# A change to a kernel

A Trainium2 kernel in raw Bass. Each change is traced through the code before it is run; then its result is given, and at the end why.

## The inputs

The reference program's inputs, by name, type and shape:

~~~text
x: float32 [4, 512, 128]
ctx_1024: float32 [4, 154, 128]
mask_Bx1xSxS2_ik1: int32 [4, 1, 512, 154]
L0_attn_Wk: float32 [128, 128]
L0_attn_Wq: float32 [128, 128]
L0_attn_Wv: float32 [128, 128]
L0_xattn_wq: float32 [128, 128]
L0_xattn_bq: float32 [128]
L0_xattn_wk: float32 [128, 128]
L0_xattn_bk: float32 [128]
L0_xattn_wv: float32 [128, 128]
L0_xattn_bv: float32 [128]
L0_xattn_wo: float32 [128, 128]
L0_xattn_bo: float32 [128]
L0_ffn_Wq: float32 [128, 128]
L0_ffn_bq: float32 [128]
L0_ffn_Wk: float32 [128, 128]
L0_ffn_bk: float32 [128]
L0_ffn_Wv: float32 [128, 128]
L0_ffn_bv: float32 [128]
L0_ffn_Wo: float32 [128, 128]
L0_ffn_bo: float32 [128]
L0_ffn_Wg: float32 [128, 8]
L0_ffn_bg: float32 [8]
L0_ffn_W1: float32 [8, 128, 512]
L0_ffn_b1: float32 [8, 512]
L0_ffn_W2: float32 [8, 512, 128]
L0_ffn_b2: float32 [8, 128]
L0_ffn_g1: float32 [128]
L0_ffn_be1: float32 [128]
L0_ffn_g2: float32 [128]
L0_ffn_be2: float32 [128]
~~~

## The kernel

This version passes the check below. Parts that the changes do not touch are left out, as marked.

~~~python
from contextlib import ExitStack
import numpy as np
import concourse.bass as bass
from concourse import mybir
F32 = mybir.dt.float32
F32R = mybir.dt.float32r
BF16 = mybir.dt.bfloat16
I32 = mybir.dt.int32
ALU = mybir.AluOpType
ACT = mybir.ActivationFunctionType
AX = mybir.AxisListType
P = 128
B = 4
S = 512
T = S // P
D = 128
H = 16
DH = D // H
HG = 4
G = H // HG
BLK = P // HG
KC = 154
KT0 = KC - P
NE = 8
# ... lines 25 to 28 left out
NEG = -1e30
# ... lines 30 to 32 left out
NROWS = 6
COL_FBQR, COL_FBKR = NROWS, NROWS + 1
VEC_XBV, VEC_XBO, VEC_FBV, VEC_FBO, VEC_G2, VEC_BE2, VEC_G1, VEC_BE1 = range(8)
def shape_constants():
    eye = np.eye(P, dtype=np.float32)
    tri = np.where(np.arange(P)[None, :] > np.arange(P)[:, None], np.float32(NEG), np.float32(0))
    sel = np.zeros((4, P, G, P), np.float32)
    for which, slots in enumerate(((1, 2), (3,), (1, 3), (2,))):
        for g in range(G):
            for hh in range(HG):
                for j in slots:
                    for d in range(DH):
                        sel[which, (HG * g + hh) * DH + d, g, BLK * hh + DH * j + d] = 1
    rep = np.zeros((P, P), np.float32)
    for hh in range(HG):
        for k in range(KT0):
            rep[k, BLK * hh + k] = 1
    rot = np.zeros((P, P), np.float32)
    half = DH // 2
    for h in range(H):
        for d in range(half):
            rot[h * DH + half + d, h * DH + d] = -1
            rot[h * DH + d, h * DH + half + d] = 1
    inv = (1.0 / np.power(np.float32(10000.0), np.arange(0, DH, 2, dtype=np.float32) / np.float32(DH))).astype(np.float32)
    freqs = np.arange(S, dtype=np.float32)[:, None] * inv[None, :]
    emb = np.concatenate([freqs, freqs], axis=-1).astype(np.float32)
    cos = np.tile(np.cos(emb).T, (H, 1)).astype(np.float32)
    sin = np.tile(np.sin(emb).T, (H, 1)).astype(np.float32)
    misc = np.zeros((P, MISC), np.float32)
    misc[:, 0:T] = -0.5
    misc[::BLK, 4] = 1.0
    misc[:, 8:8 + T * NE] = np.tile(NE - np.arange(NE), T)[None, :]
# ... lines 65 to 72 stand in the diff
    def inc(self, ins):
        self.n += 1
        return ins.then_inc(self.sem, 1)
    def wait(self):
        if self.n:
            self.eng.wait_ge(self.sem, self.n)
H_BANKS, Y_BANK = (6, 5), 7
# ... lines 80 to 90 left out
NT = (2 * S + NE * (P - 1)) // P
YG = 4
NG = -(-NT // YG)
WP = 2 * FF + FC
WSLOTS = 5
# ... lines 96 to 101 stand in the diff
GATE_AT = ((1, 2), (3, 4), (5, 6), (7, 8), (9, 10), (11, 12), (13,), (14,), (15,), (), (16, 17), (18, 19), (20, 21),
           (22, 23), (24,), ())
MOE_GAPS = (("w0", 0), ("w1", 0), ("w2", 0), ("w3", 1), ("w4", 1), ("w5a", 1), ("w5b", 1), ("w6", 0),
            ("o0", 1), ("o1", 1), ("o2", 1), ("o3", 1),
# ... lines 106 to 109 left out
X_GAPS = tuple(X_GAP_AT.values())
LAST_GAPS = ("ta", "tb", "tc", "td", "te", "tf") + X_GAPS
ONE_H_BANK = ("o0", "o1", "o2", "o3", "x0", "x1", "x2", "xq")
def gap_tiles(label):
    n = 0
    for name, count in MOE_GAPS:
        if name == label:
            return range(n, n + count)
        n += count
    assert label == "all" and n == NT, (label, n)
    return range(NT)
def gap_downs(label):
    if label == "all":
        return range(NT)
    done = 0
    for name, count in MOE_GAPS:
        n = gap_tiles(name).stop
        upto = n if name in MOE_FLUSH else max(n - 1, done)
        if name == label:
            return range(done, upto)
        done = upto
def gap_groups(label):
    return [i // YG for i in gap_downs(label) if i % YG == YG - 1 or i == NT - 1]
def h_bank(p, i):
    for label in ONE_H_BANK:
# ... lines 135 to 143 left out
TILES_BEFORE_F = gap_tiles("o3").stop
# ... lines 145 to 150 left out
def build(nc, x, ctx_in, mask, w, consts, experts_in, xs_dram, ys_dram, out):
    stack = ExitStack()
    with stack:
        def sb(name, shape, dt=F32):
            return stack.enter_context(nc.sbuf_tensor(name, shape, dt))
        def sem(name):
            return stack.enter_context(nc.semaphore(name))
        eye = sb("eye", [P, P])
# ... lines 159 to 163 left out
        cos = sb("cos", [P, S])
        sin = sb("sin", [P, S])
        misc = sb("misc", [P, MISC])
# ... lines 167 to 214 left out
        khi = sb("khi", [P, S], F32R)
        klo = sb("klo", [P, S], F32R)
        qhi = sb("qhi", [P, S], F32R)
        qlo = sb("qlo", [P, S], F32R)
        kst = sb("kst", [P, G, S], F32R)
        qst = sb("qst", [P, G, S], F32R)
        q2st = sb("q2st", [P, G, S], F32R)
        nm = sb("nm", [P, T, G, P], F32R)
        px = sb("px", [P, 2, HG, S])
        pa, pTa = px[:, 0], px[:, 1]
        rope_t, rope_f = px[:, 0], px[:, 1, 0:2]
        rep, rot = px[:, 1, 0, 0:P], px[:, 1, 0, P:2 * P]
        tri, rows = px[:, 1, 1, 0:P], px[0:NROWS, 1, 1, P:2 * P]
        lt = px[:, 1, 2, 0:P]
        ot = sb("ot", [P, G, S])
        sel = ot[:].rearrange("p w (g q) -> p w g q", g=G)
        rs = sb("rs", [P, T, H])
        on = sb("on", [P, T, D])
        onT = sb("onT", [P, S])
# ... lines 234 to 236 left out
        xn = sb("xn", [P, 2, T, D])
        x1T = sb("x1T", [P, S])
# ... lines 239 to 246 left out
        first = sb("first", [P, NE])
        reached = sb("reached", [P, NT, NE - 1])
        eid_f = sb("eid_f", [P, NT])
        eid = sb("eid", [P, 2, NT], I32)
# ... lines 251 to 260 stand in the diff
        banks = stack.enter_context(nc.psum_tensor("banks", [P, 8, 512], F32))
        bank = [banks[:, i, :] for i in range(8)]
        k = {name: sem(name) for name in (
            "front_loaded", "loaded", "casts", "zeroed", "rows_turned", "bias_cols", "rot_cols", "setup_done",
            "x_loaded", "ctx_loaded", "mask_loaded", "xs_zeroed",
            "ln_var0", "ln_var1", "ln_var2", "ln_var3", "ln_var4",
            "ln_rstd0", "ln_rstd1", "ln_rstd2", "ln_rstd3", "ln_rstd4",
            "ln_hat0", "ln_hat1", "ln_hat2", "ln_hat3",
# ... lines 269 to 272 left out
            "x_kst_mm", "x_ktail", "x_kbd_act", "x_kbd_dve", "x_qproj", "x_qhi", "x_qlo", "x_qst_mm", "x_qst",
            "x_s1", "x_max", "x_q2_mm", "x_q2_act", "x_q2_dve", "x_s2", "x_exp", "x_st", "x_expt", "x_av", "x_ot",
            "o_turned", "on_ready", "on_turned", "onT_ready", "o_proj", "x2b_ready", "hat3b_ready",
            "f_proj", "f_vp", "f_rope", "f_full", "f_hi", "f_lo", "f_v", "f_st_mm", "f_qst0", "f_st", "f_s1", "f_max",
            "f_q2_mm", "f_q2", "f_s2", "f_exp", "f_av", "f_ot", "f_ot3",
# ... lines 278 to 283 stand in the diff
        w_in = [sem(f"w_in{i}") for i in range(WSLOTS)]
        b2_in = [sem(f"b2_in{i}") for i in range(2)]
        y_kept = [sem(f"y_kept{i}") for i in range(2)]
        y_back = [sem(f"y_back{t}") for t in range(T)]
        block = stack.enter_context(nc.Block())
# ... lines 289 to 293 left out
        XQ_BANKS = (1, 2, 4, 5)
# ... lines 295 to 305 left out
        def _(sp):
            front_loads = [
                (eye[:], consts["eye"]), (tri, consts["tri"]), (misc[:], consts["misc"]),
                (wa[:, 0, :], w["L0_attn_Wk"]), (wa[:, 1, :], w["L0_attn_Wq"]), (wa[:, 2, :], w["L0_attn_Wv"]),
            ]
            loads = [
                (sel, consts["sel"].rearrange("w p g q -> p w g q")),
                (rep, consts["rep"]), (rot, consts["rot"]), (lt, consts["lt"]),
                (cos[:], consts["cos"]), (sin[:], consts["sin"]),
# ... lines 315 to 329 left out
            def load_x(b):
                sp.dma_start(xin[:], x[b].rearrange("(t p) d -> p t d", p=P)).then_inc(k["x_loaded"], 16)
            def load_ctx(b):
                sp.dma_start(ctx[:, 0, :], ctx_in[b, 0:P, :]).then_inc(k["ctx_loaded"], 16)
                sp.dma_start(ctx[0:KT0, 1, :], ctx_in[b, P:KC, :]).then_inc(k["ctx_loaded"], 16)
            def load_mask(b):
                sp.dma_start(msk[:], mask[b, 0].rearrange("(t p) k -> p t k", p=P)).then_inc(k["mask_loaded"], 16)
            def load_batch(b):
                if b < B:
                    sp.wait_ge(k["a_done"], b)
                    load_x(b)
                    sp.wait_ge(k["c_turned"], b)
                    load_ctx(b)
                    sp.wait_ge(k["mb_ready"], b)
                    load_mask(b)
            def load_expert(p, i):
# ... lines 346 to 352 stand in the diff
                             experts_in[bass.DynSlice(e, 1)].rearrange("e p c -> (e p) c")).then_inc(w_in[n % WSLOTS], 16)
                g = NG * p + i // YG
                if g >= 2:
                    sp.wait_ge(k["y_out"], g - 1)
                sp.dma_start(b2r[:, YG * (g % 2) + i % YG, :],
                             w["L0_ffn_b2"][bass.DynSlice(e, 1)].rearrange("e d -> (e d)").partition_broadcast(P),
                             ).then_inc(b2_in[g % 2], 16)
            def load_tokens(p, g):
                rows_in = xs_dram[S * g:min(S * (g + 1), NT * P)]
                if p:
                    for i in range(2):
                        sp.wait_ge(y_kept[i], 16 * (NG // 2) * p)
                if g >= 2:
                    sp.wait_ge(xs_in[g - 2], 16 * (p + 1))
                sp.dma_start(xs[:, YG * g:min(YG * (g + 1), NT), :],
                             rows_in.rearrange("(j s) d -> s j d", s=P)).then_inc(xs_in[g], 16)
            def keep_y(p, g):
                n = NG * p + g
                if p:
                    for t in range(T):
                        sp.wait_ge(y_back[t], 16 * 2 * p)
                sp.wait_ge(k["y_out"], n + 1)
                rows_out = ys_dram[S * g:min(S * (g + 1), NT * P)]
                sp.dma_start(rows_out.rearrange("(j s) d -> s j d", s=P),
                             ysb[:, n % 2, 0:min(YG, NT - YG * g), :]).then_inc(y_kept[n % 2], 16)
            load_x(0)
            for dst, src in front_loads:
                sp.dma_start(dst, src).then_inc(k["front_loaded"], 16)
            for dst, src in loads:
                sp.dma_start(dst, src).then_inc(k["loaded"], 16)
            load_ctx(0)
            load_mask(0)
            sp.wait_ge(k["zeroed"], 3)
            sp.dma_start(xs_dram.rearrange("(p a) d -> p (a d)", p=P),
                         nm[:].bitcast(F32).rearrange("p t g q -> p (t g q)")[:, 0:NT * P]).then_inc(k["xs_zeroed"], 16)
# ... lines 388 to 399 stand in the diff
                    load_expert(p, i)
                    done = i - WSLOTS + 1
                    if done % YG == 0:
                        keep_y(p, done // YG - 1)
                    if p and i == OUT_AFTER + (YG if p == B - 1 else 0):
                        sp.wait_ge(k["out_ready"], p)
                        sp.dma_start(out[p - 1].rearrange("(t p) d -> p t d", p=P), outb).then_inc(k["out_stored"], 16)
                load_batch(p + 3)
                for g in range((NT - WSLOTS) // YG, NG):
                    keep_y(p, g)
            sp.wait_ge(k["out_ready"], B)
            sp.dma_start(out[B - 1].rearrange("(t p) d -> p t d", p=P), outb).then_inc(k["out_stored"], 16)
            sp.wait_ge(k["out_stored"], 16 * B)
        @block.gpsimd
        def _(pool):
# ... lines 415 to 419 left out
            pool.memset(euler[:], float(np.e)).then_inc(k["zeroed"], 1)
# ... lines 421 to 428 left out
            def tail(p):
                n = p + 1
                if n < B:
                    rstd_of(1, n)
                    pool.tensor_tensor(xab[:], xa[:], bc(VEC_XBO), ALU.add).then_inc(k["xab_ready"], 1)
                if p >= 0:
                    rstd_of(3, p)
            def send_tokens(p):
                pool.wait_ge(k["g_slots"], p + 1)
                pool.wait_ge(k["ln_hat3"], T * (p + 1))
                if p:
                    for g in range(NG):
                        pool.wait_ge(xs_in[g], 16 * p)
                else:
                    pool.wait_ge(k["xs_zeroed"], 16)
                for j in range(2 * T):
                    pool.indirect_dma_start(xs_dram, bass.IndirectOffsetOnAxis(slot[:, p % 2, j:j + 1], 0),
                                            xn[:, p % 2, j % T, :], None).then_inc(k["xs_sent"], 16)
            def fetch_tokens(p):
                for i in range(2):
                    pool.wait_ge(y_kept[i], 16 * (NG // 2) * (p + 1))
                if p:
                    pool.wait_ge(k["out_stored"], 16 * p)
                for t in range(T):
                    for j in range(2):
                        at = slot[:, p % 2, T * j + t:T * j + t + 1]
# ... lines 455 to 461 stand in the diff
                pool.tensor_tensor(xn[:, p % 2], xn[:, p % 2], bc(VEC_BE1), ALU.add).then_inc(k["x1_ready"], 1)
            def gate_exp(p):
                pool.wait_ge(k["g_shift"], p + 1)
                pool.tensor_tensor(gs[:, 6, :], euler[:], gs[:, 5, :], ALU.pow).then_inc(k["g_exp"], 1)
            def end(p):
# ... lines 467 to 469 left out
                pool.tensor_tensor(outb, outb, x2b[:, p % 2], ALU.add).then_inc(k["out_ready"], 1)
# ... lines 471 to 473 left out
            def cross(n):
                p = n - 1
                if p >= 0:
                    gate_exp(p)
                    send_tokens(p)
# ... lines 479 to 484 left out
                pool.tensor_tensor(hat3[:], hat3[:], bc(VEC_FBO), ALU.add).then_inc(k["hat3b_ready"], 1)
# ... lines 486 to 488 left out
                pool.tensor_tensor(x2b[:, n % 2], x2[:], bc(VEC_BE2), ALU.add).then_inc(k["x2b_ready"], 1)
                if p >= 0:
                    affine_rows(p)
            rstd_of(0, 0)
            pool.wait_ge(k["loaded"], 16 * N_LOADS)
            tail(-1)
            for n in range(B):
# ... lines 496 to 504 stand in the diff
        @block.scalar
        def _(act):
# ... lines 507 to 513 stand in the diff
                        act.wait_ge(k["y_part"], n - 1)
                    for c in range(FC):
# ... lines 516 to 526 stand in the diff
                    act.wait_ge(k["f_av"], T * G * n - 1)
                for t in range(T):
                    act.wait_ge(k["a_max"], T * n + max(t, 1) + 1)
                    width = (t + 1) * P
                    act.activation(pa[:, t, 0:width], a_scores(t), ACT.Exp, bias=nmas[:, t:t + 1],
                                   scale=SCALE_A, accum_out=rsa[:, t:t + 1]).then_inc(k["a_probs"], 1)
            def a_probs_turned(n):
                if n:
                    act.wait_ge(k["f_av"], T * G * n)
                for t in range(T):
                    act.wait_ge(k["a_turned"], T * n + max(t, 1) + 1)
                    act.activation(pTa[:, t, 0:(t + 1) * P], a_scores(t), ACT.Copy).then_inc(k["a_probsT"], 1)
            def tail(p):
# ... lines 540 to 544 left out
                if ahead:
                    gelus(p - 1, "ta")
                if ahead:
                    gelus(p - 1, "tb")
                if after:
                    act.wait_ge(k["on_turned"], 2 * p + 2)
                    act.activation(onT[:], bank[4], ACT.Copy).then_inc(k["onT_ready"], 1)
                if ahead:
                    act.wait_ge(k["c_turned"], n + 1)
                    act.activation(ctxT[:], bank[0][:, 0:KC], ACT.Copy).then_inc(k["ctxT_ready"], 1)
                    act.wait_ge(k["m_turned"], n + 1)
                    act.activation(mT[:], bank[2].bitcast(BF16)[:, 0:S], ACT.Copy).then_inc(k["mT_ready"], 1)
                    act.activation(mTt[0:KT0, :], bank[2].bitcast(BF16)[0:KT0, S:2 * S], ACT.Copy).then_inc(k["mT_ready"], 1)
# ... lines 558 to 565 left out
                if ahead:
# ... lines 567 to 571 left out
                    act.activation(hatT[:], bank[4], ACT.Copy).then_inc(k["ln_T1"], 1)
                if ahead:
                    gelus(p - 1, "te")
                if ahead:
                    act.wait_ge(k["x_qproj"], n + 1)
                    act.activation(qhi[:], bank[0], ACT.Identity, bias=cols[:, ROW_XBQ:ROW_XBQ + 1]).then_inc(k["x_qhi"], 1)
# ... lines 578 to 583 left out
                if ahead:
                    for g in (0, 2):
                        act.wait_ge(k["x_qst_mm"], G * n + g + 1)
                        act.activation(qst[:, g, :], bank[XQ_BANKS[g]], ACT.Copy).then_inc(k["x_qst"], 1)
            def cross(n):
# ... lines 589 to 592 left out
                act.activation(q2st[:, 0, :], bank[XQ2_BANKS[0]], ACT.Copy).then_inc(k["x_q2_act"], 1)
# ... lines 594 to 606 left out
                act.activation(onT[:], bank[0], ACT.Copy).then_inc(k["onT_ready"], 1)
# ... lines 608 to 612 left out
                act.activation(hatT[:], bank[0], ACT.Copy).then_inc(k["ln_T2"], 1)
# ... lines 614 to 616 left out
                act.activation(qhi[:], rope_f[:, 0, :], ACT.Copy).then_inc(k["f_hi"], 1)
                gelus(p, "w5b")
                act.wait_ge(k["f_full"], 2 * n + 2)
                act.activation(khi[:], rope_f[:, 1, :], ACT.Copy).then_inc(k["f_hi"], 1)
                gelus(p, "w6")
                act.wait_ge(k["f_st_mm"], 2 * G * n + 2)
                act.activation(kst[:, 0, :], bank[ST_BANKS[1]], ACT.Identity, bias=ones_row).then_inc(k["f_st"], 1)
            def self_attention(b):
                def copy_stacks(g):
                    act.wait_ge(k["f_st_mm"], 2 * (G * b + g) + 1)
                    act.activation(qst[:, g, :], bank[ST_BANKS[2 * g]], ACT.Copy).then_inc(k["f_st"], 1)
                    act.wait_ge(k["f_st_mm"], 2 * (G * b + g) + 2)
                    act.activation(kst[:, g, :], bank[ST_BANKS[2 * g + 1]], ACT.Identity, bias=ones_row).then_inc(k["f_st"], 1)
                def copy_q2(g):
                    act.wait_ge(k["f_q2_mm"], G * b + g + 1)
                    act.activation(q2st[:, g, :], bank[q2_bank(g)], ACT.Copy).then_inc(k["f_q2"], 1)
                gelus(b - 1, "o0")
                gelus(b - 1, "o1")
                copy_stacks(1)
                copy_stacks(2)
                gelus(b - 1, "o2")
                gelus(b - 1, "o3")
                copy_q2(0)
                copy_stacks(3)
                for g in range(G):
                    for c in range(T):
                        for i in range(2):
                            act.wait_ge(k["f_s2"], NEXP * b + (g * T + c) * 2 + i + 1)
                            if g * T + c >= 2:
                                act.wait_ge(k["f_av"], T * G * b + g * T + c - 1)
                            act.activation(px[:, c % 2, 2 * i:2 * i + 2, :], banks[:, 4 + 2 * i:6 + 2 * i, :],
# ... lines 648 to 650 left out
                        if g and c == 0:
                            act.wait_ge(k["f_av"], T * G * b + g * T)
                            act.activation(ot[:, g - 1, :], bank[3], ACT.Copy).then_inc(k["f_ot"], 1)
            tail(-1)
            for n in range(B):
# ... lines 656 to 665 stand in the diff
            dve.wait_ge(k["front_loaded"], 16 * N_FRONT_LOADS)
            for dst, src in ((eye_r, eye[:]), (eye_b, eye[:]), (tri_b, tri)):
                dve.tensor_copy(dst[:], src).then_inc(k["casts"], 1)
            def ln_stats(n, src):
                for t in range(T):
                    own.inc(dve.bn_stats(stats[:, n, t, :], src[:, t, :]))
            def ln_moments(n):
                own.wait()
                own.inc(dve.tensor_tensor(lnw[:, n, 0, :], stats[:, n, :, 1], stats[:, n, :, 4], ALU.add))
                own.inc(dve.tensor_tensor(lnw[:, n, 1, :], stats[:, n, :, 1], stats[:, n, :, 4], ALU.subtract))
                own.inc(dve.tensor_tensor(lnw[:, n, 2, :], stats[:, n, :, 2], stats[:, n, :, 5], ALU.add))
                own.wait()
                own.inc(dve.tensor_tensor(lnw[:, n, 3, :], lnw[:, n, 1, :], lnw[:, n, 1, :], ALU.mult))
                own.inc(dve.tensor_scalar(lnw[:, n, 4, :], lnw[:, n, 2, :], 1.0 / D, EPS, ALU.mult, ALU.add))
                own.inc(dve.tensor_scalar(mean[:, n, :], lnw[:, n, 0, :], 0.5, None, ALU.mult))
                own.wait()
                dve.scalar_tensor_tensor(ve[:, n, :], lnw[:, n, 3, :], 0.25, lnw[:, n, 4, :], ALU.mult,
                                         ALU.add).then_inc(k[f"ln_var{n}"], 1)
            def ln_rows(n, b, src, dst, ready):
                dve.wait_ge(k[f"ln_rstd{n}"], b + 1)
                for t in range(T):
                    dve.tensor_scalar(dst[:, t, :], src[:, t, :], mean[:, n, t:t + 1], rstd[:, n, t:t + 1],
                                      ALU.subtract, ALU.mult).then_inc(ready, 1)
# ... lines 689 to 695 stand in the diff
                    if n >= 2:
                        dve.wait_ge(y_kept[n % 2], 16 * (n // 2))
                    width = min(YG, NT - YG * g)
                    dve.tensor_tensor(ysb[:, n % 2, 0:width, :], bank[Y_BANK].rearrange("p (j d) -> p j d", d=D)[:, 0:width, :],
                                      b2r[:, YG * (n % 2):YG * (n % 2) + width, :], ALU.add).then_inc(k["y_out"], 1)
            def normalise_heads(t, b, i, heads_bank):
                dve.wait_ge(k["o_turned"], T * (2 * b + i) + t + 1)
                heads = bank[heads_bank].rearrange("p (h c) -> p h c", c=BLK)
                own.inc(dve.reciprocal(rs[:, t, :].unsqueeze(2), heads[:, :, DH:DH + 1]))
                own.wait()
# ... lines 706 to 716 left out
            def front_maxima(b):
                for t in range(T):
                    dve.wait_ge(k["a_scores"], T * b + max(t, 1) + 1)
                    own.inc(dve.tensor_reduce(nma[:, t:t + 1], a_scores(t), AX.X, ALU.max, negate=True))
                    own.wait()
                    dve.tensor_scalar(nmas[:, t:t + 1], nma[:, t:t + 1], SCALE_A, None, ALU.mult).then_inc(k["a_max"], 1)
            def mask_bias(b):
                dve.wait_ge(k["mask_loaded"], 16 * (b + 1))
                dve.tensor_scalar(mb[:], msk[:], 0.0, NEG, ALU.is_equal, ALU.mult).then_inc(k["mb_ready"], 1)
            def tail(p):
                n = p + 1
                after, ahead = p >= 0, n < B
                if after:
                    dve.wait_ge(k["f_av"], T * G * (p + 1))
# ... lines 731 to 739 left out
                if ahead:
                    own.wait()
                    dve.wait_ge(k["a_out"], n + 1)
                    for t in range(T):
                        ins = dve.scalar_tensor_tensor(xa[:, t, :], bank[1][:, t * D:(t + 1) * D], ria[:, t:t + 1],
# ... lines 745 to 757 left out
                if after:
# ... lines 759 to 762 left out
                    own.wait()
# ... lines 764 to 768 left out
                if ahead:
                    dve.wait_ge(k["x_khi"], n + 1)
                    dve.scalar_tensor_tensor(klo[:, 0:KC], bank[0][:, 0:KC], cols[:, ROW_XBK:ROW_XBK + 1],
                                             khi[:, 0:KC], ALU.add, ALU.subtract).then_inc(k["x_klo"], 1)
                    dve.tensor_tensor(vx[:, :, 0:DH], bank[0][:, 160:160 + D].rearrange("p (h d) -> p h d", d=DH),
                                      vecs[:, VEC_XBV, :].rearrange("p (h d) -> p h d", d=DH), ALU.add).then_inc(k["x_v"], 1)
                    for hh in range(HG):
                        p0 = BLK * hh
                        dve.tensor_tensor(
# ... lines 778 to 780 left out
                            ALU.add).then_inc(k["x_v"], 1)
                if after:
                    ln_rows(3, p, hat3, xn[:, p % 2], k["ln_hat3"])
                if ahead:
                    dve.wait_ge(k["x_kst_mm"], n + 1)
                    for hh in (1, 3):
                        dve.tensor_scalar(diagonal(hh), key_stacks(hh), ones_row[blk(hh), :], None,
                                          ALU.add).then_inc(k["x_kbd_dve"], 1)
# ... lines 789 to 792 left out
                if ahead:
                    dve.wait_ge(k["x_qhi"], n + 1)
                    dve.scalar_tensor_tensor(qlo[:], bank[0], cols[:, ROW_XBQ:ROW_XBQ + 1], qhi[:],
                                             ALU.add, ALU.subtract).then_inc(k["x_qlo"], 1)
                if ahead:
                    add_biases(p - 1, "tf")
                if ahead:
                    for g in (1, 3):
                        dve.wait_ge(k["x_qst_mm"], G * n + g + 1)
                        dve.tensor_copy(qst[:, g, :], bank[XQ_BANKS[g]]).then_inc(k["x_qst"], 1)
# ... lines 803 to 806 left out
            def gate_step(p, i):
                flat = lambda j: gt[:, j]
                if i == 0:
                    dve.wait_ge(k["g_logits"], p + 1)
                    dve.tensor_tensor(flat(2), bank[3][:, 0:T * NE].rearrange("p (t e) -> p t e", e=NE),
                                      bg[:].unsqueeze(1).to_broadcast([P, T, NE]), ALU.add).then_inc(k["g_biased"], 1)
                    return
                own.wait()
# ... lines 815 to 829 left out
                elif i == 8:
                    dve.tensor_tensor(gs[:, 5, :], gs[:, 3, :], gs[:, 1, :], ALU.subtract).then_inc(k["g_shift"], 1)
# ... lines 832 to 838 left out
                elif i == 12:
                    dve.tensor_tensor(marks[:].rearrange("p (t e) -> p t e", e=NE), flat(6), flat(7),
                                      ALU.add).then_inc(k["g_marks"], 1)
# ... lines 842 to 873 left out
                else:
                    dve.tensor_copy(slot[:, p % 2, :], slot_f[:]).then_inc(k["g_slots"], 1)
            def end_step(p, i):
                mixed = yg[:, 0]
                if i == 0:
                    dve.wait_ge(k["x1_ready"], p + 1)
                    for t in range(T):
                        dve.wait_ge(y_back[t], 16 * 2 * (p + 1))
                        for j in range(2):
                            n = 2 * T * p + 2 * t + j
                            if j:
                                dve.wait_ge(k["y_mixed"], n)
                            dve.scalar_tensor_tensor(yg[:, 0, t, :], yg[:, j, t, :], gw[:, p % 2, j, t:t + 1],
                                                     yg[:, 0, t, :] if j else xn[:, p % 2, t, :],
                                                     ALU.mult, ALU.add).then_inc(k["y_mixed"], 1)
                        dve.wait_ge(k["y_mixed"], 2 * T * p + 2 * t + 2)
                        own.inc(dve.bn_stats(stats[:, 4, t, :], mixed[:, t, :]))
                elif i == 1:
                    ln_moments(4)
                else:
                    ln_rows(4, p, mixed, outb, k["end_hat"])
            def cross(n):
# ... lines 896 to 910 left out
                for g in range(1, G):
                    dve.wait_ge(k["x_q2_mm"], G * n + g + 1)
                    dve.tensor_copy(q2st[:, g, :], bank[XQ2_BANKS[g]]).then_inc(k["x_q2_dve"], 1)
# ... lines 914 to 934 left out
                own.wait()
# ... lines 936 to 944 left out
                for i in range(2):
                    dve.wait_ge(k["f_proj"], 4 * n + 2 * i + 1)
                    dve.scalar_tensor_tensor(rope_t[:, 2 * i, :], bank[1 + 2 * i], cols[:, ROW_FBQ + i:ROW_FBQ + i + 1],
                                             cos[:], ALU.add, ALU.mult).then_inc(k["f_rope"], 1)
                    dve.wait_ge(k["f_proj"], 4 * n + 2 * i + 2)
                    dve.scalar_tensor_tensor(rope_t[:, 2 * i + 1, :], bank[2 + 2 * i], cols[:, COL_FBQR + i:COL_FBQR + i + 1],
                                             sin[:], ALU.add, ALU.mult).then_inc(k["f_rope"], 1)
                    dve.wait_ge(k["f_rope"], 2 * (2 * n + i + 1))
                    dve.tensor_tensor(rope_f[:, i, :], rope_t[:, 2 * i, :], rope_t[:, 2 * i + 1, :], ALU.add).then_inc(k["f_full"], 1)
# ... lines 954 to 959 left out
                for i, hi, lo in ((0, qhi, qlo), (1, khi, klo)):
                    dve.wait_ge(k["f_hi"], 2 * n + i + 1)
                    dve.tensor_tensor(lo[:], rope_f[:, i, :], hi[:], ALU.subtract).then_inc(k["f_lo"], 1)
                dve.wait_ge(k["f_st_mm"], 2 * G * n + 1)
                dve.tensor_copy(qst[:, 0, :], bank[ST_BANKS[0]]).then_inc(k["f_qst0"], 1)
                add_biases(p, "w6")
            def self_attention(b):
# ... lines 967 to 978 left out
                dve.tensor_tensor(vf[:].rearrange("p t h c -> p (t h) c")[:, :, 0:DH],
                                  bank[3].rearrange("p (n d) -> p n d", d=DH),
                                  vecs[:, VEC_FBV, :].unsqueeze(1).to_broadcast([P, T, D]).rearrange("p t (h d) -> p t h d", d=DH),
                                  ALU.add).then_inc(k["f_v"], 1)
# ... lines 983 to 998 left out
            for dst, src in ((sel_r, sel), (rep_b, rep), (lt_b, lt)):
                dve.tensor_copy(dst[:], src).then_inc(k["casts"], 1)
            half = DH // 2
            for i in range(2):
                src = wf[:, i, :].rearrange("p (h d) -> p h d", d=DH)
                dst = wfr[:, i, :].rearrange("p (h d) -> p h d", d=DH)
                dve.tensor_scalar(dst[:, :, 0:half], src[:, :, half:DH], -1.0, None, ALU.mult).then_inc(k["casts"], 1)
                dve.tensor_copy(dst[:, :, half:DH], src[:, :, 0:half]).then_inc(k["casts"], 1)
# ... lines 1007 to 1014 left out
            dve.tensor_copy(cols[:, COL_FBQR:COL_FBKR + 1], bank[4][:, 0:2]).then_inc(k["setup_done"], 1)
            dve.wait_ge(k["setup_done"], 1)
            mask_bias(0)
            tail(-1)
            for n in range(B):
# ... lines 1020 to 1032 stand in the diff
            dve.wait_ge(k["end_hat"], T * B)
            dve.tensor_tensor(outb, outb, bc(VEC_G2), ALU.mult).then_inc(k["end_scaled"], 1)
            dve.wait_ge(k["end_scaled"], B)
            dve.wait_ge(k["x2b_ready"], B)
            dve.tensor_tensor(outb, outb, x2b[:, (B - 1) % 2], ALU.add).then_inc(k["out_ready"], 1)
        @block.tensor
        def _(pe):
# ... lines 1040 to 1043 left out
            def turn_tokens(p):
                for g in range(NG):
                    pe.wait_ge(xs_in[g], 16 * (p + 1))
                    if TURN_BANKS[g] == Y_BANK:
                        pe.wait_ge(k["y_out"], NG * p)
                    if TURN_BANKS[g] in TURN_BANKS[:g]:
                        pe.wait_ge(k["xT_ready"], NG * p + TURN_BANKS.index(TURN_BANKS[g]) + 1)
                    for j in range(min(YG, NT - YG * g)):
                        ins = pe.transpose(bank[TURN_BANKS[g]][:, j * P:(j + 1) * P], xs[:, YG * g + j, :], eye[:])
# ... lines 1053 to 1061 stand in the diff
                    ins = pe.matmul(bank[h_bank(p, i)][:, c * P:(c + 1) * P], wp[:, n % WSLOTS, c * P:(c + 1) * P],
                                    xT[:, i * P:(i + 1) * P], start=True, stop=True)
                ins.then_inc(k["h_ready"], 1)
            def down(p, i):
                n = NT * p + i
                if i % YG == 0:
                    pe.wait_ge(k["y_out"], NG * p + i // YG)
                pe.wait_ge(k["h_act"], n + 1)
                dst = bank[Y_BANK][:, (i % YG) * D:(i % YG + 1) * D]
                for c in range(FC):
                    ins = pe.matmul(dst, hT[:, n % 2, c * P:(c + 1) * P],
                                    wp[:, n % WSLOTS, FF + c * D:FF + (c + 1) * D], start=(c == 0), stop=(c == FC - 1))
                ins.then_inc(k["y_part"], 1)
            def experts(p, label):
                if p < 0:
                    keep_warm(4 * len(gap_tiles(label)), H_BANKS[0])
                    return
                downs = gap_downs(label)
                for i in gap_tiles(label):
                    up(p, i)
                    if i - 1 in downs:
                        down(p, i - 1)
                if downs and (label in MOE_FLUSH or label == "all"):
                    down(p, downs[-1])
            def turn_rows(n, b, src, i):
                for t in range(T):
                    pe.wait_ge(k[f"ln_hat{n}"], T * b + t + 1)
                    ins = pe.transpose(bank[i][:, t * P:(t + 1) * P], src[:, t, :], eye[:])
                ins.then_inc(k[f"ln_turned{n}"], 1)
            def turn_heads(t, i):
                for g in range(G):
                    ins = pe.transpose(bank[i][:, g * P:(g + 1) * P], ot[:, g, t * P:(t + 1) * P], eye[:])
# ... lines 1094 to 1112 left out
            def front_scores(b):
                pe.wait_ge(k["a_k"], b + 1)
                pe.wait_ge(k["a_q"], b + 1)
                for t in range(T):
                    if t == 3:
                        pe.wait_ge(k["a_v"], b + 1)
                    dst = a_scores(t)
# ... lines 1120 to 1123 left out
            def a_turn(n):
                for t in range(T):
                    pe.wait_ge(k["a_probs"], T * n + max(t, 1) + 1)
                    dst = a_scores(t)
# ... lines 1128 to 1137 left out
            def x_turn(n):
                pe.wait_ge(k["ctx_loaded"], 32 * (n + 1))
                pe.transpose(bank[0][:, 0:P], ctx[:, 0, :], eye[:])
                pe.transpose(bank[0][:, P:KC], ctx[0:KT0, 1, :], eye[0:KT0, 0:KT0]).then_inc(k["c_turned"], 1)
                pe.wait_ge(k["mb_ready"], n + 1)
                turned = bank[2].bitcast(BF16)
# ... lines 1144 to 1156 left out
            def x_key_stacks(n):
# ... lines 1158 to 1160 left out
                for g in range(G):
                    dst = bank[1 + g // 2][:, (g % 2) * KC:(g % 2 + 1) * KC]
# ... lines 1163 to 1165 left out
            def x_query_stacks(n):
# ... lines 1167 to 1169 left out
                for g in range(G):
                    dst = bank[XQ_BANKS[g]]
                    pe.matmul(dst, sel_r[:, 0, g, :], qhi[:], start=True, stop=False)
                    pe.matmul(dst, sel_r[:, 1, g, :], qlo[:], start=False, stop=True).then_inc(k["x_qst_mm"], 1)
# ... lines 1174 to 1178 left out
            def gate_ranks(p):
                pe.wait_ge(k["g_marks"], p + 1)
                dst = bank[rank_bank(p)]
# ... lines 1182 to 1339 left out
            def self_attention(b):
# ... lines 1341 to 1348 left out
                def s1(g, t, hh):
                    wait_slot(RING_ORDER.index((g, t, hh)))
                    pe.matmul(bank[s1_bank(g, t, hh)], qst[blk(hh), g, t * P:(t + 1) * P], kst[blk(hh), g, :],
                              start=True, stop=True).then_inc(k["f_s1"], 1)
                def q2(g):
                    wait_slot(RING_ORDER.index((g,)))
                    pe.wait_ge(k["f_max"], H * T * b + (g + 1) * H)
                    dst = bank[q2_bank(g)]
# ... lines 1357 to 1373 left out
                def sums_of(m):
# ... lines 1375 to 1381 left out
                    ins.then_inc(k["f_av"], 1)
# ... lines 1383 to 1401 left out
                if b:
                    pe.wait_ge(k["h_act"], NT * (b - 1) + TILES_BEFORE_F)
                    pe.wait_ge(k["y_out"], NG * (b - 1) + GROUPS_BEFORE_F)
# ... lines 1405 to 1407 left out
                for g in range(G):
                    pe.wait_ge(k["f_q2"], G * b + g + 1)
                    for c in range(T):
# ... lines 1411 to 1431 left out
                        if g == G - 1 and b + 1 < B:
# ... lines 1433 to 1435 left out
                            elif c == 1:
                                front_keys_queries(b + 1)
                            elif c == 2:
# ... lines 1439 to 1448 left out
            pe.transpose(bank[3][:, 0:NROWS], rows, eye[0:NROWS, 0:NROWS]).then_inc(k["rows_turned"], 1)
            pe.wait_ge(k["bias_cols"], 1)
            for i in range(2):
                ins = pe.matmul(bank[4][:, i:i + 1], rot, cols[:, ROW_FBQ + i:ROW_FBQ + i + 1], start=True, stop=True)
# ... lines 1453 to 1456 left out
                cross(n)
                self_attention(n)
                tail(n)
            for label in LAST_GAPS:
# ... lines 1461 to 1468 stand in the diff
    "L0_ffn_bk", "L0_ffn_Wv", "L0_ffn_bv", "L0_ffn_Wo", "L0_ffn_bo", "L0_ffn_Wg", "L0_ffn_bg",
    "L0_ffn_b2", "L0_ffn_g1", "L0_ffn_be1", "L0_ffn_g2", "L0_ffn_be2",
]
def kernel(**inputs):
# ... lines 1473 to 1477 left out
    def given(name, a):
        a = np.ascontiguousarray(a)
        arrays[f"in_{name}"] = a
        return nc.dram_tensor(f"in_{name}", a.shape, _mybir.dt.from_np(a.dtype), kind="ExternalInput").ap()
# ... lines 1482 to 1485 left out
    consts = {n: given(f"const_{n}", a) for n, a in shape_constants().items()}
    experts = given("experts", np.concatenate([
        inputs["L0_ffn_W1"],
        np.asarray(inputs["L0_ffn_W2"]).reshape(NE, FC, P, D).transpose(0, 2, 1, 3).reshape(NE, P, FF),
        np.asarray(inputs["L0_ffn_b1"]).reshape(NE, FC, P).transpose(0, 2, 1)], axis=2))
    tokens = nc.dram_tensor("expert_tokens", (NT * P, D), F32, kind="Internal").ap()
    rows = nc.dram_tensor("expert_rows", (NT * P, D), F32, kind="Internal").ap()
    out = nc.dram_tensor("out_0", (B, S, D), F32, kind="ExternalOutput").ap()
    build(nc, x, ctx, mask, w, consts, experts, tokens, rows, out)
    r = _run(nc, [arrays], core_ids=[0])
    return r.results[0]["out_0"]
~~~

## The check

Each version is built for the chip and then run in the instruction-level simulator with its race detector on. The run must end, and the outputs must be finite and agree with the reference within bounds. A version can fail by a data race, a semaphore race, a deadlock, NaN or inf, wrong values, a read of memory that it has not written, or a refusal by the build. The simulator fills memory that was never written with NaN and refuses most reads of bytes that still belong to an earlier tile.

## Change 1, to the kernel above

~~~diff
--- before.py
+++ after.py
@@ -65,8 +65,9 @@
     misc[:, 40:40 + NE * T] = np.tile(P * np.arange(T), NE)[None, :]
     misc[:, 72:72 + NE * NE] = np.tril(np.ones((NE, NE)), -1).reshape(1, -1)
     misc[:, 136:136 + NT * (NE - 1)] = np.repeat(np.arange(NT), NE - 1)[None, :]
+    slots = np.tile(np.arange(S, dtype=np.float32), (P, 1))
     lt = np.triu(np.ones((P, P), np.float32), 1)
-    return dict(eye=eye, tri=tri, lt=lt, sel=sel, rep=rep, rot=rot, cos=cos, sin=sin, misc=misc)
+    return dict(eye=eye, tri=tri, lt=lt, slots=slots, sel=sel, rep=rep, rot=rot, cos=cos, sin=sin, misc=misc)
 class Own:
     def __init__(self, eng, sem):
         self.eng, self.sem, self.n = eng, sem, 0
@@ -96,6 +97,7 @@
 MISC = 256
 TURN_BANKS = (6, 5, 7, 6)
 RANK_BANK = 6
+PLACE_BANKS = (1, 2, 4, 1)
 OUT_AFTER = 8
 W_AHEAD = 2
 RANKS_AT = 9
@@ -251,10 +253,13 @@
         place = sb("place", [P, T, NE])
         placed = sb("placed", [P, 2, T, NE])
         slot_f = sb("slot_f", [P, 2 * T])
+        slot_at = sb("slot_at", [P, NG, 2 * T])
         slot = sb("slot", [P, 2, 2 * T], I32)
         xs = sb("xs", [P, NT, D])
         xT = sb("xT", [P, NT * P])
         hT = sb("hT", [P, 2, S])
+        slot_no = px[:, 0, 0]
+        placing = (kst, qst, q2st, kst)
         ysb = xs[:, 0:2 * YG, :].rearrange("p (i j) d -> p i j d", i=2)
         yg = sb("yg", [P, 2, T, D])
         outb = yg[:, 1]
@@ -278,6 +283,7 @@
             "g_logits", "g_biased", "g_shift", "g_exp", "g_marks", "g_ranks", "g_eid", "g_slots",
             "xs_sent", "xs_turned", "xT_ready", "h_ready", "h_act", "y_part", "y_out", "x1_scaled", "x1_ready",
             "y_mixed", "end_hat", "end_scaled",
+            "slots_loaded", "xn_hi", "xn_lo", "placing_ready",
             "out_ready", "out_stored", "dve_own",
         )}
         xs_in = [sem(f"xs_in{i}") for i in range(NG)]
@@ -346,7 +352,7 @@
                 n = NT * p + i
                 if n >= WSLOTS:
                     sp.wait_ge(k["y_part"], n - WSLOTS + 1)
-                if n >= W_AHEAD:
+                if n >= W_AHEAD and p < B - 1:
                     sp.wait_ge(w_in[(n - W_AHEAD) % WSLOTS], 16 * ((n - W_AHEAD) // WSLOTS + 1))
                 e = sp.value_load(eid[0:1, p % 2, i:i + 1], min_val=0, max_val=NE - 1)
                 sp.dma_start(wp[:, n % WSLOTS, :],
@@ -388,12 +394,16 @@
             load_batch(1)
             load_batch(2)
             for p in range(B):
+                if p == B - 1:
+                    sp.wait_ge(k["f_av"], T * G * B)
+                    sp.dma_start(slot_no, consts["slots"]).then_inc(k["slots_loaded"], 16)
                 sp.wait_ge(k["g_eid"], p + 1)
                 for i in range(2):
                     load_expert(p, i)
-                sp.wait_ge(k["xs_sent"], 16 * 2 * T * (p + 1))
-                for g in range(NG):
-                    load_tokens(p, g)
+                if p < B - 1:
+                    sp.wait_ge(k["xs_sent"], 16 * 2 * T * (p + 1))
+                    for g in range(NG):
+                        load_tokens(p, g)
                 for i in range(2, WSLOTS):
                     load_expert(p, i)
                 for i in range(WSLOTS, NT):
@@ -455,7 +465,11 @@
                         pool.indirect_dma_start(yg[:, j, t, :], None, ys_dram,
                                                 bass.IndirectOffsetOnAxis(at, 0)).then_inc(y_back[t], 16)
             def affine_rows(p):
-                pool.wait_ge(k["xs_sent"], 16 * 2 * T * (p + 1))
+                if p < B - 1:
+                    pool.wait_ge(k["xs_sent"], 16 * 2 * T * (p + 1))
+                else:
+                    pool.wait_ge(k["xn_hi"], 1)
+                    pool.wait_ge(k["xn_lo"], 1)
                 pool.wait_ge(k["ln_turned3"], p + 1)
                 pool.tensor_tensor(xn[:, p % 2], xn[:, p % 2], bc(VEC_G1), ALU.mult).then_inc(k["x1_scaled"], 1)
                 pool.wait_ge(k["x1_scaled"], p + 1)
@@ -496,9 +510,9 @@
                 cross(n)
                 tail(n)
             gate_exp(B - 1)
-            send_tokens(B - 1)
+            affine_rows(B - 1)
+            pool.wait_ge(k["g_slots"], B)
             fetch_tokens(B - 2)
-            affine_rows(B - 1)
             finish(B - 2)
             fetch_tokens(B - 1)
             rstd_of(4, B - 1)
@@ -507,7 +521,7 @@
             def gelus(p, label):
                 if p < 0:
                     return
-                for i in gap_tiles(label):
+                for i in label if p == B - 1 else gap_tiles(label):
                     n = NT * p + i
                     act.wait_ge(k["h_ready"], n + 1)
                     if n >= 2:
@@ -516,11 +530,12 @@
                         ins = act.activation(hT[:, n % 2, c * P:(c + 1) * P], bank[h_bank(p, i)][:, c * P:(c + 1) * P], ACT.Gelu,
                                              bias=wp[:, n % WSLOTS, 2 * FF + c:2 * FF + c + 1])
                     ins.then_inc(k["h_act"], 1)
-            def tokens_turned(p):
-                for g in range(NG):
+            def tokens_turned(p, groups=range(NG)):
+                for g in groups:
                     act.wait_ge(k["xs_turned"], NG * p + g + 1)
                     width = min(S, NT * P - S * g)
-                    act.activation(xT[:, S * g:S * g + width], bank[TURN_BANKS[g]][:, 0:width], ACT.Identity,
+                    turned = bank[(TURN_BANKS if p < B - 1 else PLACE_BANKS)[g]]
+                    act.activation(xT[:, S * g:S * g + width], turned[:, 0:width], ACT.Identity,
                                    bias=cols[:, ROW_BE1:ROW_BE1 + 1], scale=cols[:, ROW_G1:ROW_G1 + 1]).then_inc(k["xT_ready"], 1)
             def a_exps(n):
                 if n:
@@ -656,10 +671,15 @@
                 cross(n)
                 self_attention(n)
                 tail(n)
+            act.wait_ge(k["ln_hat3"], T * B)
+            act.activation(khi[:], xn[:, (B - 1) % 2].rearrange("p t d -> p (t d)"), ACT.Copy).then_inc(k["xn_hi"], 1)
             for label in LAST_GAPS:
                 gelus(B - 2, label)
-            tokens_turned(B - 1)
-            gelus(B - 1, "all")
+            tokens_turned(B - 1, (0, 1))
+            for g in range(NG):
+                if 1 <= g < NG - 1:
+                    tokens_turned(B - 1, (g + 1,))
+                gelus(B - 1, range(YG * g, min(YG * (g + 1), NT)))
         @block.vector
         def _(dve):
             own = Own(dve, k["dve_own"])
@@ -689,7 +709,7 @@
             def add_biases(p, label):
                 if p < 0:
                     return
-                for g in gap_groups(label):
+                for g in label if p == B - 1 else gap_groups(label):
                     n = NG * p + g
                     dve.wait_ge(k["y_part"], NT * p + min(YG * (g + 1), NT))
                     dve.wait_ge(b2_in[n % 2], 16 * b2_loads(n))
@@ -1020,13 +1040,42 @@
                 cross(n)
                 self_attention(n)
                 tail(n)
-            for i in range(1, 25):
+            def place_tokens(g):
+                if g == NG - 1:
+                    dve.wait_ge(k["xs_turned"], NG * (B - 1) + 1)
+                for t in range(T):
+                    own.inc(dve.tensor_scalar(placing[g][:, t, :], slot_no, slot_at[:, g, t:t + 1], None, ALU.is_equal))
+                for t in range(T):
+                    if t == 0:
+                        own.wait()
+                    ins = dve.scalar_tensor_tensor(placing[g][:, t, :], slot_no, slot_at[:, g, T + t:T + t + 1],
+                                                   placing[g][:, t, :], ALU.is_equal, ALU.add)
+                ins.then_inc(k["placing_ready"], 1)
+            gate_step(B - 1, 1)
+            dve.wait_ge(k["xn_hi"], 1)
+            dve.tensor_tensor(klo[:], xn[:, (B - 1) % 2].rearrange("p t d -> p (t d)"), khi[:],
+                              ALU.subtract).then_inc(k["xn_lo"], 1)
+            for i in range(2, 24):
                 gate_step(B - 1, i)
-            for label in LAST_GAPS:
+            own.wait()
+            for g in range(NG):
+                own.inc(dve.tensor_scalar(slot_at[:, g, :], slot_f[:], -float(S * g), None, ALU.add))
+            gate_step(B - 1, 24)
+            dve.wait_ge(k["slots_loaded"], 16)
+            place_tokens(0)
+            for label in LAST_GAPS[:4]:
                 add_biases(B - 2, label)
-            for i in range(3):
-                end_step(B - 2, i)
-            add_biases(B - 1, "all")
+            place_tokens(1)
+            for label in LAST_GAPS[4:]:
+                add_biases(B - 2, label)
+            place_tokens(2)
+            place_tokens(3)
+            add_biases(B - 1, (0,))
+            end_step(B - 2, 0)
+            add_biases(B - 1, (1,))
+            end_step(B - 2, 1)
+            end_step(B - 2, 2)
+            add_biases(B - 1, (2, 3))
             end_step(B - 1, 0)
             end_step(B - 1, 1)
             end_step(B - 1, 2)
@@ -1053,9 +1102,11 @@
                     ins.then_inc(k["xs_turned"], 1)
             def up(p, i):
                 n = NT * p + i
-                if i == 0:
+                if p == B - 1:
+                    pe.wait_ge(k["xT_ready"], NG * p + i // YG + 1)
+                elif i == 0:
                     pe.wait_ge(k["xT_ready"], NG * (p + 1))
-                else:
+                if i:
                     pe.wait_ge(k["h_act"], NT * p + h_free(p, i))
                 pe.wait_ge(w_in[n % WSLOTS], 16 * (n // WSLOTS + 1))
                 for c in range(FC):
@@ -1461,8 +1512,27 @@
                 experts(B - 2, label)
                 if label == "tc":
                     gate_ranks(B - 1)
-            turn_tokens(B - 1)
-            experts(B - 1, "all")
+            def place_tokens(g):
+                dst = bank[PLACE_BANKS[g]][:, 0:min(S, NT * P - S * g)]
+                if g == 0:
+                    pe.wait_ge(k["xn_lo"], 1)
+                if PLACE_BANKS[g] in PLACE_BANKS[:g]:
+                    pe.wait_ge(k["xT_ready"], NG * (B - 1) + PLACE_BANKS.index(PLACE_BANKS[g]) + 1)
+                pe.wait_ge(k["placing_ready"], g + 1)
+                for t in range(T):
+                    pe.matmul(dst, khi[:, t * P:(t + 1) * P], placing[g][:, t, 0:dst.shape[1]], start=(t == 0), stop=False)
+                    ins = pe.matmul(dst, klo[:, t * P:(t + 1) * P], placing[g][:, t, 0:dst.shape[1]], start=False,
+                                    stop=(t == T - 1))
+                ins.then_inc(k["xs_turned"], 1)
+            place_tokens(0)
+            place_tokens(1)
+            for i in range(NT):
+                up(B - 1, i)
+                if i:
+                    down(B - 1, i - 1)
+                if i in (YG - 2, 2 * YG - 2):
+                    place_tokens(i // YG + 2)
+            down(B - 1, NT - 1)
 _WEIGHTS = [
     "L0_attn_Wk", "L0_attn_Wq", "L0_attn_Wv", "L0_xattn_wq", "L0_xattn_bq", "L0_xattn_wk", "L0_xattn_bk",
     "L0_xattn_wv", "L0_xattn_bv", "L0_xattn_wo", "L0_xattn_bo", "L0_ffn_Wq", "L0_ffn_bq", "L0_ffn_Wk",
~~~

### Trace

1. Hunks in order.
- Constant `slots` [128,512]; `PLACE_BANKS = (1, 2, 4, 1)`; `slot_at` [128,NG,8]; aliases `slot_no = px[:, 0, 0]`, `placing = (kst, qst, q2st, kst)`.
- Semaphores `slots_loaded`, `xn_hi`, `xn_lo`, `placing_ready`.
- SP: the `W_AHEAD` wait is dropped for p=3; `slots` is loaded after `f_av`; the `xs_sent` wait and `load_tokens(3, g)` are dropped.
- Pool: `send_tokens(3)` removed, `affine_rows(3)` moved ahead of `fetch_tokens(2)`, `g_slots` wait added.
- ACT: `khi` copy of `xn[:, 1]`; `tokens_turned` per group, interleaved with `gelus`.
- DVE: `klo`, `slot_at`, `place_tokens`; `add_biases(3)` interleaved with `end_step(2)`.
- PE: `up` waits per group; `place_tokens` replaces `turn_tokens(3)`.

2. Constants. NT = (1024 + 8·127)//128 = 15, NG = 4, T = G = B = 4. `slot_at` adds 128 bytes per partition. Group 3 has width min(512, 1920−1536) = 384.

3. Weight slots. For p=3, n = 45..59. The wait `y_part >= n - WSLOTS + 1` stays, so slot n%5 is refilled only after `down(n-5)`, which waited `h_act` and, through `up`, `w_in`. One load per `w_in` semaphore is in flight, so the removed wait only throttled. The `b2r` load for g = 12..15 still waits `y_out >= g - 1`.

4. `slot_no`. The DMA into `px[:, 0, 0]` waits `f_av >= 64`, the last `sums_of`, which follows the ACT exps into `px`. DVE reads it after `slots_loaded >= 16`. Could SP stall ahead of work that `f_av` = 64 needs? The wait stands after the whole p=2 trip, and the p=2 loads and keeps need nothing from SP's p=3 trip. One DMA on that semaphore gives one value.

5. `xn[:, 1]`, `khi`, `klo`. ACT reads `xn` after `ln_hat3 >= 16`, the last `ln_rows(3, 3)`. DVE waits `xn_hi`, which carries that order, and reads `khi`. Pool scales `xn` only after `xn_hi` and `xn_lo`. The last PE readers of `khi`/`klo` are the stack matmuls; ACT waited `f_st_mm` in `copy_stacks(3)`, and `f_lo` precedes those matmuls. Both outputs are F32R from ACT and DVE, the form already used for `qhi` and `lo[:]`, and the matmul pairs F32R with F32R. PE waits `xn_lo >= 1` at g=0.

6. `slot_at` and `placing` on DVE. `own.wait()` precedes the reads of `slot_f`; the bodies of gate steps 9–11 and 13–23 are left out. `gate_step(3, 24)` begins with `own.wait()`, covering the four `slot_at` writes. In `place_tokens` one `own.wait()` separates the four writes from the four read-modify-writes. The stacks were last read by PE scores before `f_av` = 64, which DVE waited in `tail(3)`. For g=3, `kst` is reused after `xs_turned >= 13`; `turn_tokens` gave 12 for p=0..2, and 13 is PE `place_tokens(0)`. Only the last of four instructions increments `placing_ready`; the Trainium skill, "PSUM — Partial Sum Buffer", gives the VectorE queue as strict FIFO, and `gelus` with `h_act` uses that same last-instruction form.

7. Values. Matmul: `khi[:, t]` is [token, d], `placing[g][:, t]` is [token, slot], so `dst` is [d, slot], the layout of `xT`. Slot s lands at column s − 512g. Empty slots give 0. `start` is set once per group, each within one bank.

8. Place banks. ACT reads bank 1, 2, 4, 1 after `xs_turned >= 13..16`. Reuse of bank 1 waits `xT_ready >= 13`. Earlier readers of bank 4 in `tail(3)` (`onT`) feed `o_proj` and `ln_hat3`, hence `xn_lo`. Banks 1, 2, 4 differ from `H_BANKS` (6,5) and `Y_BANK` 7. The old `turn_tokens` wait `y_out >= 12` reappears in `down(3, 0)`. The rank reads precede `g_slots` on DVE and so `placing_ready`, which PE waits before `up(3, 0)`; `rank_bank` and `h_free` are left out.

9. `xT` overwrite. ACT writes group 0 after its last `gelus(2, …)`, which waited `h_ready` of tile 14, so all p=2 `up` reads are complete.

10. Deadlock in the tail. PE: place0, place1, up0, up1, down0, up2, down1, place2 (i=2), …, place3 (i=6). ACT: tt0, tt1, gelus 0–3, tt2, gelus 4–7, tt3. `tt2` needs `xs_turned` 15, given at i=2; `up(4)` needs `xT_ready` 14, `up(8)` 15, `up(12)` 16, given after gelus 7. DVE issues place2 and place3 after all `add_biases(2)`, which need only p=2 work. `add_biases(3,(0,))` (n=12) needs `y_part` 49 and `y_kept[0] >= 96`; SP issues all p=2 keeps before its p=3 trip. `end_step(2, 0)` needs `x1_ready` 3 and `y_back` 96 from `fetch_tokens(2)`, which needs `y_kept` 96 and `out_stored` 32, stored in SP's p=2 trip. The bodies of `end` and `finish` are partly left out. For the `out[2]` store at i = 12, `out_ready` 3 follows `end_step(2, 2)`, behind `add_biases(1)`, needing `y_part` 53 and tiles up to 7, loaded earlier. No cycle appears.

11. Waits lost with `load_tokens(3)` include `y_kept >= 96`, guarding `xs` against the keeps. `ysb` writes for n = 12..15 wait `y_kept[n%2] >= 96, 96, 112, 112`, which still cover the previous keep of that half. `y_kept[0]` counts stay unambiguous, since keep 14 needs `y_out` 15, after DVE's wait for 112.

12. `ys_dram`. `keep_y(3, g)` waits `y_back[t] >= 96`, so it follows `fetch_tokens(2)`. SP reaches `keep_y(3, 0)` at i=8 (done = 4), and the fetch does not depend on it.

13. Pool move. `affine_rows(3)` waits `ln_turned3 >= 4`. `x1_ready` order becomes: p=2 in `cross(3)`, then p=3, as before, giving 3 then 4. `send_tokens(3)` carried `g_slots >= 4`, restored for `fetch_tokens(3)`. It also carried `xs_in`, guarding only `xs_dram`. `fetch_tokens(2)` writes `yg` after `out_stored >= 32`. `end_step(2)` reads `xn[:, 0]`, untouched. Does `slot[:, 1]`, written by gate step 24, race with `fetch_tokens(1)`? That step's position relative to cross-engine waits is only later than before.

14. Interleaved DVE steps. `end_step(2, 1)` starts with `own.wait()` in `ln_moments`, covering the `bn_stats`. `own.n` counts at trace time and includes the new increments in program order. `gate_step(3, 1)` before the `klo` write changes no count. `gap_groups` and `gap_tiles` get only strings, and for p=3 `gelus` and `add_biases` loop over their ranges or tuples directly.

15. Place(1) ordering. DVE issues it after `add_biases(2)` of "ta".."td"; PE needs it only after all `LAST_GAPS`. Place(0) on DVE needs gate steps fed by `gate_ranks(3)` at "tc"; PE gaps "ta".."tc" may need `y_out` from DVE's `add_biases`, but the earlier order also put all gate steps first, and steps 1–24 kept that place, so the PE side reaches `gate_ranks` without them. ACT's `xn_hi` precedes its gap gelus and needs only DVE's `tail(3)`.

16. Weighing. No traced wait fails, and every new operand has a legal engine and a writer before its read. The riskiest new access is the second fill of `kst` as `placing[3]` against PE's group-0 reads, closed by `dve.wait_ge(k["xs_turned"], NG * (B - 1) + 1)`; next is the DMA into `px`, closed by `f_av >= T * G * B`. Residual risk lies in omitted tail lines on banks 1 and 2. The version is expected to pass.

Verdict before the run: it passes the check (chance of passing: 70 in 100).

### Result

The version deadlocked.

~~~text
DeadlockException: Deadlock detected!
simulate(): machine quiescent with 17 timeline(s) still parked — deadlock:
  core 0 I-1183: parked on SemWait { wait: SyncWait { sync_type: semaphore, id: 216, ant_name: Some("y_out"), wait_mode: sem_ge_imm, wait_value: Some(11), wait_reg: None }, receive_overhead_ns: 0 }
  core 0 I-1787: parked on SemWait { wait: SyncWait { sync_type: semaphore, id: 240, ant_name: Some("y_kept0"), wait_mode: sem_ge_imm, wait_value: Some(96), wait_reg: None }, receive_overhead_ns: 8 }
  core 0 I-2920: parked on SemWait { wait: SyncWait { sync_type: semaphore, id: 213, ant_name: Some("h_ready"), wait_mode: sem_ge_imm, wait_value: Some(45), wait_reg: None }, receive_overhead_ns: 4 }
  core 0 I-4895: parked on SemWait { wait: SyncWait { sync_type: semaphore, id: 222, ant_name: Some("slots_loaded"), wait_mode: sem_ge_imm, wait_value: Some(16), wait_reg: None }, receive_overhead_ns: 7 }
[cut]
~~~

## Trying a fix

The printed part of the cut message shows a wait for `slots_loaded` at 16 and one for `y_out` at 11. The first is DVE's, ahead of `place_tokens(0)`. SP's `keep_y(2, 2)` has n = 10 and waits for `y_out` 11, which DVE gives in `add_biases(B - 2, label)` over `LAST_GAPS`, after that wait. SP issues the `slots` DMA only in trip 3, behind `keep_y(2, 2)` and `keep_y(2, 3)`: a cycle. Pool's `y_kept0` 96 and ACT's `h_ready` 45 hang on it; PE's `down(2, 12)` also needs `y_out` 11. A repair must issue the DMA before SP's last two keeps of trip 2, still after `f_av` 64. Behind the trip's expert loads it delays none of them; moving DVE's placements after all gaps would give up their interleaving.

~~~diff
--- before.py
+++ after.py
@@ -395,7 +395,4 @@
             load_batch(2)
             for p in range(B):
-                if p == B - 1:
-                    sp.wait_ge(k["f_av"], T * G * B)
-                    sp.dma_start(slot_no, consts["slots"]).then_inc(k["slots_loaded"], 16)
                 sp.wait_ge(k["g_eid"], p + 1)
                 for i in range(2):
@@ -416,4 +413,7 @@
                         sp.dma_start(out[p - 1].rearrange("(t p) d -> p t d", p=P), outb).then_inc(k["out_stored"], 16)
                 load_batch(p + 3)
+                if p == B - 2:
+                    sp.wait_ge(k["f_av"], T * G * B)
+                    sp.dma_start(slot_no, consts["slots"]).then_inc(k["slots_loaded"], 16)
                 for g in range((NT - WSLOTS) // YG, NG):
                     keep_y(p, g)
~~~

SP reaches the DMA after `load_expert(2, 14)`, which needs `y_part` 40, the down of tile 9. That needs only `y_out` 10, so DVE's placement is not behind it. `f_av` 64 precedes the last gaps and needs neither late keep. DVE then gets `slots_loaded`, gives `y_out` 11 and 12, and both keeps run. The space and counts stay the same. What remains is a second fault the deadlock hid, such as a race on `px` or the place banks in left-out lines, or a wrong value. Chance of passing: 80 in 100.

The patched version passed the check.

The run confirms that the cycle is gone; the patched version was not run on a chip. It cures the fault and keeps the change. The forecast's "DVE's placement is not behind it" is false: the DMA now follows `load_expert(2, 14)`, so the placement is behind `y_part` 40. Issuing it just after `load_expert(2, 12)`, which needs `y_part` 38, would take the DMA off the wait for `y_part` 40. The forecast's "A repair must issue the DMA before SP's last two keeps of trip 2" is too strict: placing DVE's `slots_loaded` wait and its placements after all the p=2 bias adds would break the cycle as well.

## Why change 1 failed

The rule comes from the code: an engine passes no `wait_ge` until it is met, so everything that SP has to pass before a `dma_start` is a condition of that DMA's semaphore. The original kernel had the same keeps, but no `slots_loaded` wait stood before DVE's bias adds. A chip would hang too: the Trainium skill, "Debugging Trainium Hangs", lists unsatisfiable semaphore waits as a cause.

The trace in hindsight. Step 4 went wrong: "the p=2 loads and keeps need nothing from SP's p=3 trip". It asked only whether `f_av` = 64 could be reached, and never followed the `y_out` wait inside `keep_y(2, 2)` back to DVE. The printed DVE tail shows `dve.wait_ge(k["slots_loaded"], 16)` above both `add_biases(B - 2, label)` loops.

Step 10 held both halves. It noted that "SP issues all p=2 keeps before its p=3 trip" and read that as reassurance, and it said that the p=2 adds "need only p=2 work", which is false: they stand behind the new wait. Its "No cycle appears" falls with that.

Step 15 checked the entry to `place_tokens(0)` only against `gate_ranks(3)` and skipped the wait just above it. Step 16's "No traced wait fails" and the verdict rest on these steps.

To carry over. When a change adds a wait on a DMA semaphore in raw Bass, list every wait that the issuing engine passes before that `dma_start`, the end of the previous loop trip included. Check that none of them depends, directly or through the waits of other engines, on an increment placed after the new wait on the waiting engine.
